# A change to a kernel

A Trainium2 kernel in raw Bass. Each change is traced through the code before it is run; then its result is given, and at the end why.

## The inputs

From the reference program:

~~~python
kernel_name = 'mk_adaln_d1_jaxref_r8_9a4510'
~~~

The reference program's inputs, by name, type and shape:

~~~text
L0_attn_x: float32 [8, 512, 128]
L0_attn_norm_w: float32 [128]
L0_attn_Wq: float32 [64, 128]
L0_attn_Wk: float32 [64, 128]
L0_attn_Wv: float32 [64, 128]
L0_attn_wi_w: float32 [1, 128]
L0_attn_wi_b: float32 [1]
L0_attn_wf_w: float32 [1, 128]
L0_attn_wf_b: float32 [1]
L0_attn_Wo: float32 [64, 128]
L0_attn_bo: float32 [64]
L0_attn_Wout: float32 [128, 64]
L0_ffn_Wr: float32 [128, 8]
L0_ffn_br: float32 [8]
L0_ffn_W1: float32 [8, 128, 256]
L0_ffn_b1: float32 [8, 256]
L0_ffn_W2: float32 [8, 256, 128]
L0_ffn_b2: float32 [8, 128]
L0_c: float32 [8, 128]
L0_wmod: float32 [128, 768]
~~~

## The kernel

This version passes the check below. Parts that the changes do not touch are left out, as marked.

~~~python
import concourse.bass as bass
from concourse import mybir
from contextlib import ExitStack
def adaln_mlstm_moe_kernel(
    nc: bass.Bass,
    x_in: bass.AP,
    norm_w: bass.AP,
    Wq: bass.AP,
    Wk: bass.AP,
    Wv: bass.AP,
    wi_w: bass.AP,
    wi_b: bass.AP,
    wf_w: bass.AP,
    wf_b: bass.AP,
    Wo: bass.AP,
    bo: bass.AP,
    Wout: bass.AP,
    Wr: bass.AP,
    br: bass.AP,
    W1: bass.AP,
    b1: bass.AP,
    W2: bass.AP,
# ... lines 23 to 26 left out
):
# ... lines 28 to 30 left out
    ALU = mybir.AluOpType
    ACT = mybir.ActivationFunctionType
    P = 128
    B, T, D = x_in.shape
    DH = Wq.shape[0]
    E = Wr.shape[1]
    FF = W1.shape[2]
    NT = T // P
    NU = FF // P
    N = E * NU
    LAG = 3
    NMOD = wmod.shape[1] // D
    LN_EPS, RMS_EPS = 1e-5, 1e-6
    SCALE = float(DH) ** -0.5
    FAR = 1e30
    NZ = DH + 2
    NVO = NZ + DH
    NS = DH + 1
    LO = 32
    GK = P
    R_C, R_B1, R_WI, R_WF, R_NORM, R_END = 0, B, B + E * NU, B + E * NU + 1, B + E * NU + 2, B + E * NU + 3
    WIDTH = [T - P * j for j in range(NT)]
    START = [sum(WIDTH[:j]) for j in range(NT)]
    NW = sum(WIDTH)
    CONSTS = 8 + E
    POOL_STEPS = (1, 8, 9, 10, 11, 12, 13, 14, 15)
    LAST_STEPS = (1, 4, 6, 8, 10, 12)
    CHUNKS = ((0, 1), (1, 2), (2, 4), (4, E))
    ctx = ExitStack()
    with ctx:
        def sb(name, shape, dt=fp32):
            return ctx.enter_context(nc.sbuf_tensor(name, shape, dt))
        def sem(name):
            return ctx.enter_context(nc.semaphore(name))
        ident = sb("ident", [P, P])
# ... lines 66 to 79 left out
        w2_raw = sb("w2_raw", [P, E, NU, D])
        b2_raw = sb("b2_raw", [GK, D])
# ... lines 82 to 95 left out
        wout_ga = sb("wout_ga", [DH, B, D])
        w1_hi = sb("w1_hi", [D, E, FF], fp32r)
        w1_lo = sb("w1_lo", [D, E, FF], fp32r)
        w2_hi = sb("w2_hi", [P, E, NU, D], fp32r)
        w2_lo = sb("w2_lo", [P, E, NU, D], fp32r)
        neg_b1 = sb("neg_b1", [P, N])
        b1_sel = sb("b1_sel", [P, N, LO + E])
        b2_hi = sb("b2_hi", [GK, D], fp32r)
        b2_lo = sb("b2_lo", [GK, D], fp32r)
        x_all = sb("x_all", [P, B * T])
        h2_hi = sb("h2_hi", [D, 2 * T], fp32r)
        h2_lo = sb("h2_lo", [D, 2 * T], fp32r)
        gate_rows = sb("gate_rows", [E, T])
        gateT = sb("gateT", [GK, 2 * T], fp32r)
        gate_bc = [sb(f"gate_bc{k}", [P, E, T]) for k in range(2)]
        gates_d = nc.dram_tensor("gates_d", [B, E * T], fp32).ap()
        stats = [sb(f"stats{k}", [P, NT, 6]) for k in range(2)]
        mv = [sb(f"mv{k}", [P, NT, 2]) for k in range(2)]
        var_eps = [sb(f"var_eps{k}", [P, NT]) for k in range(2)]
# ... lines 115 to 124 left out
        qq = sb("qq", [2 * DH, T], fp32r)
        qz = sb("qz", [2 * DH, T], fp32r)
# ... lines 127 to 144 left out
        top_d = sb("top_d", [P, NT])
        top_e2 = sb("top_e2", [P, NT])
        top_s = sb("top_s", [P, NT])
        top_g = sb("top_g", [P, 2, NT])
        gate_a = sb("gate_a", [P, NT, E])
        gate_b = sb("gate_b", [P, NT, E])
        gates = sb("gates", [P, NT, E])
        hg = [sb(f"hg{k}", [P, T]) for k in range(4)]
        hg_hi = [sb(f"hg_hi{k}", [P, T], fp32r) for k in range(4)]
        hg_lo = [sb(f"hg_lo{k}", [P, T], fp32r) for k in range(4)]
        y_sb = sb("y_sb", [D, T])
        bank = [ctx.enter_context(nc.psum_tensor(f"bank{k}", [P, 512], fp32)) for k in range(8)]
        up_bank, gate_bank, y_bank = bank[0:4], bank[3], bank[4]
        bA, bB, bC = bank[5], bank[6], bank[7]
# ... lines 159 to 165 left out
        s_b2 = sem("s_b2")
# ... lines 167 to 178 left out
        s_dve0 = sem("s_dve0")
        s_mods = sem("s_mods")
        s_diag = sem("s_diag")
        s_gab = sem("s_gab")
        s_wga = sem("s_wga")
        s_zero = sem("s_zero")
        s_mask0 = sem("s_mask0")
        s_b1 = sem("s_b1")
        s_b2w = sem("s_b2w")
        s_b2s = sem("s_b2s")
        s_b2z = sem("s_b2z")
        s_b2h = sem("s_b2h")
        s_b2l = sem("s_b2l")
# ... lines 192 to 204 left out
        s_qkT = sem("s_qkT")
        s_kqlo = sem("s_kqlo")
        s_qz = sem("s_qz")
# ... lines 208 to 248 left out
        s_gates = sem("s_gates")
        s_gT = sem("s_gT")
        s_grow = sem("s_grow")
        s_gst = sem("s_gst")
        s_gbc = [sem(f"s_gbc{k}") for k in range(len(CHUNKS))]
        s_ghi = sem("s_ghi")
        s_glo = sem("s_glo")
# ... lines 256 to 265 left out
        def vzo(j, start, stop):
            o = j % 2 * NVO
            return (bA, bB)[j // 2][:, o + start:o + stop]
# ... lines 269 to 271 left out
        def row(ap, b):
            return ap[:, bass.ds(b * T, T)]
        def row2(ap, b):
            return ap[:, b % 2 * T:(b % 2 + 1) * T]
        def bcast(ap, n):
            return ap.unsqueeze(2).to_broadcast([ap.shape[0], ap.shape[1], n])
        def wait_apart(eng, of, value):
            eng.wait_ge(of, value)
        def pool_steps(live):
            return POOL_STEPS if live(N) else LAST_STEPS
        def los(n, by_pool, steps=POOL_STEPS):
            return sum(1 for m in range(n + 1) if (m % N in steps) == by_pool)
        def last_turns(body):
            body(B - 3, True, True, False, lambda n: True)
            body(B - 2, True, False, False, lambda n: True)
            body(B - 1, False, False, False, lambda n: n < N)
        @block.sync
        def _(sp):
            def load_x(b, n, of):
                sp.dma_start(x_all[:, b * T:(b + n) * T].rearrange("p (j d) -> p j d", j=n * NT),
                             x_v[b:b + n].rearrange("b p j d -> p b j d").rearrange("p b j d -> p (b j) d")).then_inc(of, 16)
            sp.dma_start(small_rows[R_C:R_C + B, :], c_in).then_inc(s_small, 16)
            sp.dma_start(small_rows[R_B1:R_WI, :], b1.rearrange("e (u f) -> (e u) f", f=P)).then_inc(s_small, 16)
            sp.dma_start(small_rows[R_WI:R_WF, :], wi_w).then_inc(s_small, 16)
            load_x(0, 1, s_x0)
            sp.dma_start(wout_raw[:, :], Wout).then_inc(s_wqko, 16)
            sp.dma_start(wmod_sb[:, :], wmod).then_inc(s_wmod, 16)
            load_x(1, 1, s_x_row1)
            sp.dma_start(wr_sb[:, :], Wr).then_inc(s_bc, 16)
            sp.dma_start(zb_bc[:, 0:1], wi_b.partition_broadcast(P)).then_inc(s_bc, 16)
            sp.dma_start(zb_bc[:, 1:2], wf_b.partition_broadcast(P)).then_inc(s_bc, 16)
            sp.dma_start(bo_bc[:, :], bo.partition_broadcast(P)).then_inc(s_bc, 16)
            sp.dma_start(br_bc[:, :], br.partition_broadcast(P)).then_inc(s_bc, 16)
            sp.dma_start(w1_raw[:, :, :], W1.rearrange("e h f -> h e f")).then_inc(s_w1, 16)
            sp.dma_start(w2_raw[:, :, :, :].rearrange("f e u h -> f (e u) h"),
                         W2.rearrange("e (u f) h -> f (e u) h", f=P)).then_inc(s_w2, 16)
            sp.dma_start(b2_raw[0:E, :], b2).then_inc(s_b2, 16)
            sp.dma_start(b2_raw[LO:LO + E, :], b2).then_inc(s_b2, 16)
            load_x(2, B - 2, s_x_rest)
            def gates_out(b):
                sp.wait_ge(s_grow, b + 1)
                sp.dma_start(gates_d[b].rearrange("(e t) -> e t", e=E), gate_rows[:, :]).then_inc(s_gst, 16)
                if b >= 2:
                    sp.wait_ge(s_hg, (b - 1) * N)
                sp.wait_ge(s_gst, 16 * (b + 1))
                for k, (lo, hi) in enumerate(CHUNKS):
                    sp.dma_start(gate_bc[b % 2][:, lo:hi, :].rearrange("p e t -> p (e t)"),
                                 gates_d[b, lo * T:hi * T].partition_broadcast(P)).then_inc(s_gbc[k], 16)
            gates_out(0)
            for b in range(B):
                if b + 1 < B:
                    gates_out(b + 1)
                sp.wait_ge(s_o, b + 1)
                sp.dma_start(out_v[bass.ds(b, 1)].rearrange("b p j d -> p (b j) d"),
                             row(x_all, b).rearrange("p (j d) -> p j d", j=NT)).then_inc(s_out, 16)
            sp.wait_ge(s_out, 16 * B)
        @block.gpsimd
        def _(pool):
            g = nc.gpsimd
            pool.dma_start(vo_raw[0:DH, :], Wv).then_inc(s_wvo, 16)
            pool.dma_start(vo_raw[DH:2 * DH, :], Wo).then_inc(s_wvo, 16)
            g.memset(ident[:, :], 0.0).then_inc(s_pool, 1)
            g.memset(tri[:, :], 1.0).then_inc(s_pool, 1)
            g.memset(far[:, :], 0.0).then_inc(s_pool, 1)
            g.memset(minus_half[:, :], -0.5).then_inc(s_const, 1)
            g.memset(qz[0:DH, :].bitcast(fp32), 0.0).then_inc(s_const, 1)
            pool.wait_ge(s_pool, 3)
            g.affine_select(out=ident[:, :], in_=ident[:, :], compare_op=ALU.not_equal, fill=1.0, base=0,
# ... lines 340 to 349 left out
            pool.wait_ge(s_const, CONSTS)
            def norm(k, b, first=False):
                wait_apart(pool, s_mv[k], b + 1)
                g.tensor_scalar(var_eps[k][:, :], mv[k][:, :, 1], LN_EPS, None, ALU.add).then_inc(s_ve[k], 1)
                if k == 0 and not first:
                    wait_apart(pool, s_xT, b)
                g.tensor_tensor(xn[k][:, :, :], row(x_all, b).rearrange("p (j d) -> p j d", j=NT),
                                bcast(mv[k][:, :, 0], D), ALU.subtract).then_inc(s_xc[k], 1)
                pool.wait_ge(s_ve[k], b + 1)
                g.tensor_tensor(rstd[k][:, :], var_eps[k][:, :], minus_half[:, :], ALU.pow).then_inc(s_rs[k], 1)
                pool.wait_ge(s_xc[k], b + 1)
                wait_apart(pool, s_rs[k], b + 1)
                g.tensor_tensor(xn[k][:, :, :], xn[k][:, :, :], bcast(rstd[k][:, :], D), ALU.mult).then_inc(s_xn[k], 1)
            def body(b, end, start, ahead, live):
                m1, m2 = b + 1, b + 2
                for t in range(LAG, N + LAG):
# ... lines 366 to 372 left out
                    if t == 10 and end:
                        pool.wait_ge(s_h2, m1 + 1)
                        pool.wait_ge(s_h2hi, m1 + 1)
                        g.tensor_tensor(row2(h2_lo, m1), h2T[:, :], row2(h2_hi, m1).bitcast(fp32), ALU.subtract).then_inc(s_h2lo, 1)
                    if live(t - 1) and (t - 1) % N in pool_steps(live):
                        k = (t - 1) % 4
                        pool.wait_ge(s_hghi, b * N + t)
                        g.tensor_tensor(hg_lo[k][:, :], hg[k][:, :], hg_hi[k][:, :].bitcast(fp32), ALU.subtract).then_inc(s_lo_pool, 1)
            norm(0, 0, first=True)
            g.memset(b1_sel[:, :, :], 0.0).then_inc(s_mask0, 1)
            g.memset(mask_e[:, :, :], 0.0).then_inc(s_mask0, 1)
            pool.wait_ge(s_mask0, 2)
            g.affine_select(out=mask_e[:, :, :], in_=mask_e[:, :, :], compare_op=ALU.not_equal, fill=1.0, base=0,
                            pattern=[[1, E], [0, NU], [-1, E]], channel_multiplier=0).then_inc(s_mask0, 1)
            body(-2, False, True, True, lambda n: False)
            body(-1, True, True, True, lambda n: n >= N)
# ... lines 389 to 392 left out
        def _(act):
            a = nc.scalar
            act.dma_start(small_rows[R_WF:R_NORM, :], wf_w).then_inc(s_small, 16)
            act.dma_start(small_rows[R_NORM:R_END, :], norm_w.rearrange("(a n) -> a n", a=1)).then_inc(s_small, 16)
            act.dma_start(qk_raw[0:DH, :], Wq).then_inc(s_wqko, 16)
            act.dma_start(qk_raw[DH:2 * DH, :], Wk).then_inc(s_wqko, 16)
            act.wait_ge(s_cols, 1)
            a.activation(tanh_c[:, :], cols[:, R_C:R_C + B], ACT.Tanh, scale=0.5).then_inc(s_tanhc, 1)
            act.wait_ge(s_mods, 1)
            act.wait_ge(s_dve0, 3)
            def weights(p, j):
                last = a.activation(ew[:, START[j]:START[j] + P], mb[:, j, :], ACT.Exp, bias=a_col[:, j:j + 1], scale=-1.0)
                if j < NT - 1:
                    last = a.activation(ew[:, START[j] + P:START[j] + WIDTH[j]], bB[:, P * (j + 1):T],
                                        ACT.Exp, bias=a_col[:, j:j + 1], scale=-1.0)
                last.then_inc(s_E, 1)
            def body(b, end, start, ahead, live, weights_hi=False):
                m1, m2 = b + 1, b + 2
                for t in range(LAG, N + LAG):
                    if t == 10 and end:
                        a.activation(row2(h2_hi, m1), bC[:, :], ACT.Identity, bias=mods[:, 3, bass.ds(m1, 1)],
                                     scale=mods[:, 4, bass.ds(m1, 1)]).then_inc(s_h2hi, 1)
                    if t == 7 and start:
                        act.wait_ge(s_qk, m2 + 1)
                        a.activation(kk[DH:2 * DH, :], bB[DH:2 * DH, :], ACT.Copy)
                        a.activation(qq[0:DH, :], bB[0:DH, :], ACT.Copy).then_inc(s_qkT, 1)
                    if live(t - 1):
                        k = (t - 1) % 4
                        act.wait_ge(s_hg, b * N + t)
                        a.activation(hg_hi[k][:, :], hg[k][:, :], ACT.Copy).then_inc(s_hghi, 1)
                    if weights_hi and t == 7:
                        act.wait_ge(s_w1, 16)
                        a.activation(w1_hi[:, :, :], w1_raw[:, :, :], ACT.Copy).then_inc(s_whi, 1)
                        act.wait_ge(s_w2, 16)
                        a.activation(w2_hi[:, :, :, :], w2_raw[:, :, :, :], ACT.Copy).then_inc(s_whi, 1)
                    if t == 4 and end:
                        act.wait_ge(s_hhT, m1 + 1)
                        a.activation(hhT[:, :], bB[0:DH, :], ACT.Copy).then_inc(s_hhc, 1)
                    if t == 5 and start:
                        act.wait_ge(s_xT, m2 + 1)
                        a.activation(hT[:, :], bA[:, :], ACT.Identity, bias=mods[:, 0, bass.ds(m2, 1)],
                                     scale=mods[:, 1, bass.ds(m2, 1)]).then_inc(s_hT, 1)
# ... lines 435 to 437 left out
                    if t == 8 and start:
                        a.activation(h_ga[:, :], hT[:, :], ACT.Copy, scale=mods[:, 2, bass.ds(m2, 1)]).then_inc(s_hga, 1)
                    if t == 9 and end:
                        act.wait_ge(s_x2T, m1 + 1)
                        a.activation(h2T[:, :], bC[:, :], ACT.Identity, bias=mods[:, 3, bass.ds(m1, 1)],
                                     scale=mods[:, 4, bass.ds(m1, 1)]).then_inc(s_h2, 1)
                    if t == 10 and start:
                        act.wait_ge(s_zo, m2 + 1)
                        a.activation(th[:, :, :], zo[:, :, :], ACT.Tanh, scale=0.5).then_inc(s_th, 1)
                    if t == 12 and end:
                        act.wait_ge(s_td, m1 + 1)
                        a.activation(top_e2[:, :], top_d[:, :], ACT.Exp).then_inc(s_te, 1)
                    if start and t in (14, 15, 16):
                        if t == 14:
                            act.wait_ge(s_mask, m2 + 1)
                        if t == 16:
                            weights(m2, 3)
                        weights(m2, t - 14)
                    if t == N - 2 and end:
                        act.wait_ge(s_gT, m1 + 1)
                        if m1 >= 1:
                            act.wait_ge(s_gst, 16 * m1)
                        a.activation(gate_rows[:, :], gate_bank[0:E, :], ACT.Copy).then_inc(s_grow, 1)
                        a.activation(row2(gateT, m1)[0:E, :], gate_bank[0:E, :], ACT.Copy).then_inc(s_ghi, 1)
                if live(N - 1):
                    act.wait_ge(s_dn, b * N + N)
                    a.activation(y_sb[:, :], y_bank[:, :], ACT.Copy, scale=mods[:, 5, bass.ds(b, 1)]).then_inc(s_ysb, 1)
            body(-2, False, True, True, lambda n: False, weights_hi=True)
            body(-1, True, True, True, lambda n: n >= N)
            for b in range(B - 3):
# ... lines 468 to 470 left out
        def _(dve):
            v = nc.vector
            def norm_stats(k, b):
                for j in range(NT):
                    last = v.bn_stats(stats[k][:, j, :], x_all[:, bass.ds(b * T + j * P, P)])
                last.then_inc(s_st[k], 1)
            def norm_aggr(k, b):
                wait_apart(dve, s_st[k], b + 1)
                for j in range(NT):
                    last = v.bn_aggr(mv[k][:, j, :], stats[k][:, j, :])
                last.then_inc(s_mv[k], 1)
            v.memset(gateT[:, :].bitcast(fp32), 0.0).then_inc(s_zero, 1)
            dve.wait_ge(s_colsT, 1)
            v.tensor_copy(cols[:, :], bank[0][:, 0:R_END]).then_inc(s_cols, 1)
            dve.wait_ge(s_tanhc, 1)
            v.scalar_tensor_tensor(silu_c[:, :], tanh_c[:, :], 1.0, cols[:, R_C:R_C + B], ALU.add, ALU.mult).then_inc(s_silu, 1)
            dve.wait_ge(s_x0, 16)
            norm_stats(0, 0)
# ... lines 489 to 494 left out
            v.tensor_scalar(wvzo[:, NZ:NVO], bank[2][:, DH:2 * DH], nw, None, ALU.mult)
            v.tensor_copy(woutT[:, :], bank[3][0:DH, 0:D]).then_inc(s_proj, 1)
            dve.wait_ge(s_mod, 1)
            md = bank[4][:, 0:NMOD * B].rearrange("p (m b) -> p m b", m=NMOD)
# ... lines 499 to 515 left out
            def row_diag():
                dve.wait_ge(s_dve0, 3)
                v.tensor_tensor(diag_ga[:, :, :], ident[:, :].unsqueeze(1).to_broadcast([P, B, D]),
                                bcast(mods[:, 2, :], D), ALU.mult).then_inc(s_diag, 1)
            def row_weights():
                dve.wait_ge(s_gab, 2)
                for n in range(2):
                    v.scalar_tensor_tensor(wout_ga[:, 4 * n:4 * n + 4, :],
                                           bank[n][0:DH, :].rearrange("p (b d) -> p b d", b=4), 0.5,
                                           woutT[:, :].unsqueeze(1).to_broadcast([DH, 4, D]),
                                           ALU.mult, ALU.mult).then_inc(s_wga, 1)
            def b1_parts():
                dve.wait_ge(s_mask0, 3)
                v.tensor_scalar(neg_b1[:, :], cols[:, R_B1:R_WI], -1.0, None, ALU.mult)
                for o in (0, LO):
                    last = v.tensor_tensor(b1_sel[:, :, o:o + E], mask_e[:, :, :], bcast(cols[:, R_B1:R_WI], E), ALU.mult)
                last.then_inc(s_b1, 1)
            def b2_parts():
                dve.wait_ge(s_b2w, 1)
                dve.wait_ge(s_b2, 32)
                for o in (0, LO):
                    last = v.tensor_tensor(b2_raw[o:o + E, :], b2_raw[o:o + E, :], bank[2][o:o + E, 0:D], ALU.add)
                last.then_inc(s_b2s, 1)
                v.memset(b2_hi[:, :].bitcast(fp32), 0.0)
                v.memset(b2_lo[:, :].bitcast(fp32), 0.0).then_inc(s_b2z, 1)
                dve.wait_ge(s_b2z, 1)
                dve.wait_ge(s_b2s, 1)
                v.tensor_copy(b2_hi[0:E, :], b2_raw[0:E, :])
                v.tensor_copy(b2_hi[LO:LO + E, :], b2_raw[LO:LO + E, :]).then_inc(s_b2h, 1)
                dve.wait_ge(s_b2h, 1)
                v.tensor_tensor(b2_lo[0:E, :], b2_raw[0:E, :], b2_hi[0:E, :].bitcast(fp32), ALU.subtract).then_inc(s_b2l, 1)
            def weights_lo(n, q):
                raw, hi, lo = ((w1_raw, w1_hi, w1_lo), (w2_raw, w2_hi, w2_lo))[n]
                dve.wait_ge(s_whi, n + 1)
                v.tensor_tensor(lo[:, 2 * q:2 * q + 2], raw[:, 2 * q:2 * q + 2], hi[:, 2 * q:2 * q + 2].bitcast(fp32),
                                ALU.subtract).then_inc(s_wlo, 1)
            def scores_times_weights(m, j):
                src = (bC[:, 0:T], bA[:, 0:WIDTH[1]], bC[:, 0:WIDTH[2]], bA[:, WIDTH[1]:T])[j]
                dve.wait_ge(s_E, m * NT + (1, 2, 4, 3)[j])
                dve.wait_ge(s_S, m * NT + (1, 3, 4, 3)[j])
                w = ew[:, START[j]:START[j] + WIDTH[j]]
                v.tensor_tensor(w, w, src, ALU.mult).then_inc(s_P, 1)
            def body(b, end, start, ahead, live, first=False):
                m1, m2 = b + 1, b + 2
                def middle(t):
                    if end:
                        if t == 3:
                            dve.wait_ge(s_den, m1 * 2 + 2)
                            v.reciprocal(rden[:, :], den[:, :]).then_inc(s_rd, 1)
                        if t == 6:
                            wait_apart(dve, s_x1, m1 + 1)
                            norm_stats(1, m1)
                        if t == 11:
                            dve.wait_ge(s_lgp, m1 + 1)
                            v.tensor_tensor(lg[:, :, :], bC[:, 0:NT * E].rearrange("p (j e) -> p j e", j=NT),
                                            br_bc[:, :].unsqueeze(1).to_broadcast([P, NT, E]), ALU.add).then_inc(s_lg, 1)
                        if t == 12:
                            dve.wait_ge(s_mx, m1 + 1)
                            v.tensor_tensor(top_d[:, :], mx[:, :, 1], mx[:, :, 0], ALU.subtract).then_inc(s_td, 1)
                            for j in range(NT):
                                last = v.max_index(ix[:, j, :], mx[:, j, :], lg[:, j, :])
                            last.then_inc(s_ix, 1)
                        if t == 13:
                            dve.wait_ge(s_te, m1 + 1)
                            v.tensor_scalar(top_s[:, :], top_e2[:, :], 1.0, None, ALU.add).then_inc(s_ts, 1)
                            dve.wait_ge(s_ix, m1 + 1)
                            v.tensor_tensor(gate_a[:, :, :], iota_b, ix[:, :, 0:1].to_broadcast([P, NT, E]), ALU.is_equal)
                            v.tensor_tensor(gate_b[:, :, :], iota_b, ix[:, :, 1:2].to_broadcast([P, NT, E]), ALU.is_equal)
                    if start:
                        if t == 7:
                            dve.wait_ge(s_qkT, m2 + 1)
                            v.tensor_tensor(kk[0:DH, :], bB[DH:2 * DH, :], kk[DH:2 * DH, :].bitcast(fp32), ALU.subtract)
                            v.tensor_tensor(qq[DH:2 * DH, :], bB[0:DH, :], qq[0:DH, :].bitcast(fp32), ALU.subtract).then_inc(s_kqlo, 1)
                        if t == 8:
                            v.tensor_copy(qz[DH:2 * DH, :], qq[0:DH, :]).then_inc(s_qz, 1)
                        if t == 9:
                            dve.wait_ge(s_rms, m2 + 1)
                            v.tensor_tensor(rms2[:, :], rms[:, :], rms[:, :], ALU.mult).then_inc(s_rms2, 1)
                            v.reciprocal(rms_inv[:, :], rms[:, :])
                            v.tensor_copy(vs[:, :, DH], rms[:, :])
                    if ahead and t == 4:
                        norm_stats(0, b + 3)
                def after(t):
                    if end:
# ... lines 600 to 602 left out
                        if t == 5:
                            dve.wait_ge(s_x1p, m1 + 1)
                            v.tensor_tensor(row(x_all, m1), row(x_all, m1), bC[:, :], ALU.add).then_inc(s_x1, 1)
                        if t == 6:
                            norm_aggr(1, m1)
# ... lines 608 to 615 left out
                    if end and t == 13:
                        dve.wait_ge(s_g1, m1 + 1)
                        v.tensor_tensor(top_g[:, 1, :], top_g[:, 0, :], top_e2[:, :], ALU.mult).then_inc(s_g2, 1)
                        v.tensor_tensor(gate_a[:, :, :], gate_a[:, :, :], bcast(top_g[:, 0, :], E), ALU.mult)
                        dve.wait_ge(s_g2, m1 + 1)
                        v.tensor_tensor(gate_b[:, :, :], gate_b[:, :, :], bcast(top_g[:, 1, :], E), ALU.mult).then_inc(s_gab2, 1)
                        dve.wait_ge(s_gab2, m1 + 1)
                        v.tensor_tensor(gates[:, :, :], gate_a[:, :, :], gate_b[:, :, :], ALU.add).then_inc(s_gates, 1)
                    if start:
                        if t == 7:
                            dve.wait_ge(s_ms, m2 + 1)
                            v.tensor_scalar(ms_eps[:, :], bA[:, 0:NT], RMS_EPS, None, ALU.add).then_inc(s_mse, 1)
                        if t == 9:
                            dve.wait_ge(s_vz, m2 + 1)
# ... lines 630 to 638 left out
                            wait_apart(dve, s_z, m2 + 1)
                            v.tensor_tensor_scan(zp[:, :], ones[:, 0:NT - 1], zg[:, 0:NT - 1, 1], 0.0, ALU.mult, ALU.add).then_inc(s_zp, 1)
                            dve.wait_ge(s_rms2, m2 + 1)
                            for h in range(2):
# ... lines 643 to 645 left out
                        if t == 11:
                            dve.wait_ge(s_F, m2 + 1)
                            v.tensor_tensor(a_col[:, :], zg[:, :, 0], bA[:, F0:F0 + NT], ALU.subtract).then_inc(s_a, 1)
                        if t == 12:
                            dve.wait_ge(s_aT, m2 + 1)
                            v.tensor_tensor_scan(m_row[0:1, :], bA[0:1, :], neg_row[0:1, :], -3e38, ALU.max, ALU.max).then_inc(s_M, 1)
                        if t == 13:
                            dve.wait_ge(s_Mb, m2 + 1)
                            v.tensor_tensor(mb[:, :, :], bB[:, :].rearrange("p (j t) -> p j t", j=NT),
                                            far[:, :].unsqueeze(1).to_broadcast([P, NT, P]), ALU.add).then_inc(s_mask, 1)
                        if t in (14, 15):
                            scores_times_weights(m2, t - 14)
# ... lines 658 to 664 left out
                for t in range(LAG, N + LAG):
                    if live(t):
                        n, k = t % N, t % 4
                        own = b if t < N else b + 1
                        if n in [NU * lo for lo, hi in CHUNKS]:
                            dve.wait_ge(s_gbc[[NU * lo for lo, hi in CHUNKS].index(n)], 16 * (own + 1))
                        dve.wait_ge(s_up, b * N + (t + 1))
                        v.scalar_tensor_tensor(hg[k][:, :], up_bank[n % 4][:, :], neg_b1[:, n:n + 1],
                                               gate_bc[own % 2][:, n // NU, :], ALU.max, ALU.mult).then_inc(s_hg, 1)
                    if t == N - 1 and end:
                        dve.wait_ge(s_ghi, m1 + 1)
                        v.tensor_tensor(row2(gateT, m1)[LO:LO + E, :], gate_rows[:, :],
                                        row2(gateT, m1)[0:E, :].bitcast(fp32), ALU.subtract).then_inc(s_glo, 1)
                    middle(t)
                    if live(t - 1) and (t - 1) % N not in pool_steps(live):
                        k = (t - 1) % 4
                        dve.wait_ge(s_hghi, b * N + t)
                        v.tensor_tensor(hg_lo[k][:, :], hg[k][:, :], hg_hi[k][:, :].bitcast(fp32), ALU.subtract).then_inc(s_lo_dve, 1)
                    after(t)
                    if first and t == 6:
# ... lines 685 to 700 left out
                    dve.wait_ge(s_den, m2 * 2 + 1)
                    v.scalar_tensor_tensor(den[:, :], pv[:, :, DH], -1.0, den[:, :], ALU.mult, ALU.max).then_inc(s_den, 1)
                if live(N - 1):
                    dve.wait_ge(s_yT, b + 1)
                    v.tensor_tensor(row(x_all, b), row(x_all, b), bC[:, :], ALU.add).then_inc(s_o, 1)
            F0 = 8
            pv = bA[:, 0:NT * NS].rearrange("p (j n) -> p j n", j=NT)
            vz = [k[:, 0:2 * NVO].rearrange("p (j n) -> p j n", j=2) for k in (bA, bB)]
            iota_b = iota_e[:, :].unsqueeze(1).to_broadcast([P, NT, E])
            dve.wait_ge(s_bc, 80)
            dve.wait_ge(s_x_row1, 16)
            body(-2, False, True, True, lambda n: False, first=True)
            dve.wait_ge(s_x_rest, 16)
# ... lines 714 to 718 left out
        def _(pe):
            t_ = nc.tensor
            pe.wait_ge(s_const, 3)
            pe.wait_ge(s_small, 80)
            t_.transpose(bank[0][:, 0:R_END], small_rows[:, :], ident[0:R_END, 0:R_END]).then_inc(s_colsT, 1)
            pe.wait_ge(s_wqko, 48)
            pe.wait_ge(s_wvo, 32)
            t_.transpose(bank[1][:, 0:2 * DH], qk_raw[:, :], ident[:, :])
            t_.transpose(bank[2][:, 0:2 * DH], vo_raw[:, :], ident[:, :])
            t_.transpose(bank[3][0:DH, 0:D], wout_raw[:, :], ident[:, :]).then_inc(s_wT, 1)
            pe.wait_ge(s_silu, 1)
            pe.wait_ge(s_wmod, 16)
# ... lines 731 to 735 left out
            def row_weights(n):
                pe.wait_ge(s_diag, 1)
                t_.matmul(bank[n][:, :], ones[:, :], diag_ga[:, 4 * n:4 * n + 4, :].rearrange("p b d -> p (b d)"),
                          start=True, stop=True).then_inc(s_gab, 1)
            def scores(j, dst):
                t_.matmul(dst, kk[:, j * P:(j + 1) * P], qq[:, j * P:T], start=True, stop=False)
                t_.matmul(dst, kk[:, j * P:(j + 1) * P], qz[:, j * P:T], start=False, stop=True).then_inc(s_S, 1)
            def chain(b, end, start, t):
                m1, m2 = b + 1, b + 2
# ... lines 745 to 762 left out
                if start:
# ... lines 764 to 770 left out
                    if t == 6:
                        pe.wait_ge(s_hT, m2 + 1)
                        t_.matmul(bB[:, :], wqk[:, :], hT[:, :], start=True, stop=True).then_inc(s_qk, 1)
                    if t == 7:
                        pe.wait_ge(s_sq, m2 + 1)
# ... lines 776 to 784 left out
                if start:
                    if t == 11:
# ... lines 787 to 789 left out
                        F = bA[:, F0:F0 + NT]
                        t_.matmul(F, tri[:, :], zg[:, :, 1], start=True, stop=False, skip_group_check=True)
                        pe.wait_ge(s_zp, m2 + 1)
                        t_.matmul(F[:, 1:NT], ones[:, :], zp[:, :], start=False, stop=True, skip_group_check=True).then_inc(s_F, 1)
                    if t == 12:
                        pe.wait_ge(s_a, m2 + 1)
# ... lines 796 to 798 left out
                        if end:
                            pe.wait_ge(s_lg, m1 + 1)
                        pe.wait_ge(s_qz, m2 + 1)
                        scores(0, bC[:, 0:T])
                    if t == 13:
                        pe.wait_ge(s_zo, m2 + 1)
                        pe.wait_ge(s_M, m2 + 1)
                        t_.matmul(bB[:, :], ones[0:1, :], m_row[0:1, :], start=True, stop=True).then_inc(s_Mb, 1)
                    if t == 14:
                        scores(1, bA[:, 0:WIDTH[1]])
# ... lines 809 to 819 left out
            def keep_busy(n):
                for _ in range(n):
                    t_.matmul(bank[3][:, 0:P], ident[:, :], ones[:, :], start=True, stop=True)
            def body(b, end, start, ahead, live, first=False, opening=False):
                for t in range(LAG, N + LAG):
# ... lines 825 to 828 left out
                    if live(t):
# ... lines 830 to 834 left out
                            pe.wait_ge(s_h2lo, 1)
                        if t == N and not opening:
                            pe.wait_ge(s_h2lo, own + 1)
                        if b * N + t >= 4:
                            pe.wait_ge(s_hg, b * N + (t - 3))
                        if t == N - 1 and end:
                            pe.wait_ge(s_ghi, b + 2)
                        w_hi, w_lo = (w[:, e, u * P:(u + 1) * P] for w in (w1_hi, w1_lo))
                        hx, hl, dst = row2(h2_hi, own), row2(h2_lo, own), up_bank[n % 4][:, :]
                        t_.matmul(dst, w_hi, hx, start=True, stop=False)
                        t_.matmul(dst, w_lo, hx, start=False, stop=False)
                        t_.matmul(dst, w_hi, hl, start=False, stop=True).then_inc(s_up, 1)
                    if live(t - LAG):
                        n, k = (t - LAG) % N, (t - LAG) % 4
                        e, u = divmod(n, NU)
                        w_hi, w_lo = w2_hi[:, e, u, :], w2_lo[:, e, u, :]
                        pe.wait_ge(s_hghi, b * N + (n + 1))
                        t_.matmul(y_bank[:, :], w_hi, hg_hi[k][:, :], start=n == 0, stop=False)
                        t_.matmul(y_bank[:, :], w_lo, hg_hi[k][:, :], start=False, stop=False)
                        if n == 0:
                            pe.wait_ge(s_glo, b + 1)
                            t_.matmul(y_bank[:, :], b2_hi[:, :], row2(gateT, b), start=False, stop=False)
                            t_.matmul(y_bank[:, :], b2_lo[:, :], row2(gateT, b), start=False, stop=False)
                        if n in pool_steps(live):
                            pe.wait_ge(s_lo_pool, b * los(N - 1, True) + los(n, True, pool_steps(live)))
                        else:
                            pe.wait_ge(s_lo_dve, b * los(N - 1, False) + los(n, False, pool_steps(live)))
                        t_.matmul(y_bank[:, :], w_hi, hg_lo[k][:, :], start=False, stop=n == N - 1).then_inc(s_dn, 1)
                    if t == N - 2 and end:
                        pe.wait_ge(s_gates, b + 2)
                        if live(N - 5):
                            pe.wait_ge(s_hg, b * N + (N - 4))
                        for k in range(NT):
                            last = t_.transpose(gate_bank[0:E, k * P:(k + 1) * P], gates[:, k, :], ident[:, :])
                        last.then_inc(s_gT, 1)
                    if t == 9 and start:
                        wait_apart(pe, s_kqlo, b + 3)
                        pe.wait_ge(s_mse, b + 3)
                        for j in range(NT):
                            last = t_.matmul(vzo(j, 0, NVO), hT[:, j * P:(j + 1) * P], wvzo[:, :], start=True, stop=True)
# ... lines 875 to 881 left out
                    if first and t in (8, 10):
                        row_weights((t - 8) // 2)
                    if first and t == 12:
                        pe.wait_ge(s_b1, 1)
                        pe.wait_ge(s_w2, 16)
                        for n in range(N):
                            last = t_.matmul(bank[2][0:LO + E, 0:D], b1_sel[:, n, :], w2_raw[:, n // NU, n % NU, :],
                                             start=n == 0, stop=n == N - 1)
                        last.then_inc(s_b2w, 1)
                if live(N - 1):
                    pe.wait_ge(s_ysb, b + 1)
                    for k in range(NT):
                        last = t_.transpose(bC[:, k * P:(k + 1) * P], y_sb[:, k * P:(k + 1) * P], ident[:, :])
# ... lines 895 to 898 left out
            pe.wait_ge(s_zero, 1)
            pe.wait_ge(s_b2l, 1)
            body(-1, True, True, True, lambda n: n >= N, opening=True)
            for b in range(B - 3):
                body(b, True, True, True, lambda n: True)
            last_turns(body)
_INS = ["L0_attn_x", "L0_attn_norm_w", "L0_attn_Wq", "L0_attn_Wk", "L0_attn_Wv", "L0_attn_wi_w", "L0_attn_wi_b",
        "L0_attn_wf_w", "L0_attn_wf_b", "L0_attn_Wo", "L0_attn_bo", "L0_attn_Wout", "L0_ffn_Wr", "L0_ffn_br",
        "L0_ffn_W1", "L0_ffn_b1", "L0_ffn_W2", "L0_ffn_b2", "L0_c", "L0_wmod"]
def kernel(**inputs):
# ... lines 909 to 914 left out
    for name in _INS:
        a = _np.ascontiguousarray(inputs[name])
        arrays[f"in_{name}_dram"] = a
        args.append(nc.dram_tensor(f"in_{name}_dram", a.shape, _mybir.dt.from_np(a.dtype), kind="ExternalInput").ap())
    shape = inputs["L0_attn_x"].shape
    args.append(nc.dram_tensor("out_0_dram", shape, _mybir.dt.float32, kind="ExternalOutput").ap())
# ... lines 921 to 924 left out
~~~

## The check

Each version is built for the chip and then run in the instruction-level simulator with its race detector on. The run must end, and the outputs must be finite and agree with the reference within bounds. A version can fail by a data race, a semaphore race, a deadlock, NaN or inf, wrong values, a read of memory that it has not written, or a refusal by the build. The simulator fills memory that was never written with NaN and refuses most reads of bytes that still belong to an earlier tile. The race detector takes semaphore waits and drains, with what follows from them, as order. Queue order serves between TensorE's matmuls and transposes, except in the row-tile case below; on another engine it does not order a compute instruction's write after an earlier compute instruction's read, whatever the distance. It also counts as data races, when nothing orders them, two engines on one PSUM bank and 32-partition quadrant, reads included; two matmuls from different row tiles of one tiling mode into one bank and quadrant; and two Pool instructions in which different Q7 cores both read or both write the same 16 partitions, the cores being counted from each operand's start partition. A wait on an engine's compute instruction covers its earlier compute instructions. Most reads of SBUF or PSUM bytes last written under another tensor's name are refused, padding included.

## Change 1, to the kernel above

~~~diff
--- before.py
+++ after.py
@@ -46,7 +46,7 @@
     NZ = DH + 2
     NVO = NZ + DH
     NS = DH + 1
-    LO = 32
+    LO, LO2 = 32, 64
     GK = P
     R_C, R_B1, R_WI, R_WF, R_NORM, R_END = 0, B, B + E * NU, B + E * NU + 1, B + E * NU + 2, B + E * NU + 3
     WIDTH = [T - P * j for j in range(NT)]
@@ -99,13 +99,12 @@
         w2_hi = sb("w2_hi", [P, E, NU, D], fp32r)
         w2_lo = sb("w2_lo", [P, E, NU, D], fp32r)
         neg_b1 = sb("neg_b1", [P, N])
-        b1_sel = sb("b1_sel", [P, N, LO + E])
-        b2_hi = sb("b2_hi", [GK, D], fp32r)
-        b2_lo = sb("b2_lo", [GK, D], fp32r)
+        b1_sel = sb("b1_sel", [P, N, LO2 + E])
+        b2_parts3 = sb("b2_parts3", [GK, D], fp32r)
         x_all = sb("x_all", [P, B * T])
         h2_hi = sb("h2_hi", [D, 2 * T], fp32r)
         h2_lo = sb("h2_lo", [D, 2 * T], fp32r)
-        gate_rows = sb("gate_rows", [E, T])
+        gate_rows = sb("gate_rows", [LO2 + E, T])
         gateT = sb("gateT", [GK, 2 * T], fp32r)
         gate_bc = [sb(f"gate_bc{k}", [P, E, T]) for k in range(2)]
         gates_d = nc.dram_tensor("gates_d", [B, E * T], fp32).ap()
@@ -148,7 +147,7 @@
         top_g = sb("top_g", [P, 2, NT])
         gate_a = sb("gate_a", [P, NT, E])
         gate_b = sb("gate_b", [P, NT, E])
-        gates = sb("gates", [P, NT, E])
+        gates = sb("gates", [P, NT, LO2 + LO])
         hg = [sb(f"hg{k}", [P, T]) for k in range(4)]
         hg_hi = [sb(f"hg_hi{k}", [P, T], fp32r) for k in range(4)]
         hg_lo = [sb(f"hg_lo{k}", [P, T], fp32r) for k in range(4)]
@@ -182,6 +181,7 @@
         s_gab = sem("s_gab")
         s_wga = sem("s_wga")
         s_zero = sem("s_zero")
+        s_gz = sem("s_gz")
         s_mask0 = sem("s_mask0")
         s_b1 = sem("s_b1")
         s_b2w = sem("s_b2w")
@@ -307,10 +307,11 @@
                          W2.rearrange("e (u f) h -> f (e u) h", f=P)).then_inc(s_w2, 16)
             sp.dma_start(b2_raw[0:E, :], b2).then_inc(s_b2, 16)
             sp.dma_start(b2_raw[LO:LO + E, :], b2).then_inc(s_b2, 16)
+            sp.dma_start(b2_raw[LO2:LO2 + E, :], b2).then_inc(s_b2, 16)
             load_x(2, B - 2, s_x_rest)
             def gates_out(b):
                 sp.wait_ge(s_grow, b + 1)
-                sp.dma_start(gates_d[b].rearrange("(e t) -> e t", e=E), gate_rows[:, :]).then_inc(s_gst, 16)
+                sp.dma_start(gates_d[b].rearrange("(e t) -> e t", e=E), gate_rows[0:E, :]).then_inc(s_gst, 16)
                 if b >= 2:
                     sp.wait_ge(s_hg, (b - 1) * N)
                 sp.wait_ge(s_gst, 16 * (b + 1))
@@ -416,6 +417,7 @@
                         act.wait_ge(s_qk, m2 + 1)
                         a.activation(kk[DH:2 * DH, :], bB[DH:2 * DH, :], ACT.Copy)
                         a.activation(qq[0:DH, :], bB[0:DH, :], ACT.Copy).then_inc(s_qkT, 1)
+                        a.activation(qz[DH:2 * DH, :], bB[0:DH, :], ACT.Copy).then_inc(s_qz, 1)
                     if live(t - 1):
                         k = (t - 1) % 4
                         act.wait_ge(s_hg, b * N + t)
@@ -447,18 +449,21 @@
                     if t == 12 and end:
                         act.wait_ge(s_td, m1 + 1)
                         a.activation(top_e2[:, :], top_d[:, :], ACT.Exp).then_inc(s_te, 1)
+                    if t == N - 2 and end:
+                        act.wait_ge(s_gT, m1 + 1)
+                        if m1 >= 1:
+                            act.wait_ge(s_gst, 16 * m1)
+                            act.wait_ge(s_glo, m1)
+                        a.activation(gate_rows[:, :], gate_bank[0:LO2 + E, :], ACT.Copy).then_inc(s_grow, 1)
                     if start and t in (14, 15, 16):
                         if t == 14:
                             act.wait_ge(s_mask, m2 + 1)
                         if t == 16:
                             weights(m2, 3)
                         weights(m2, t - 14)
-                    if t == N - 2 and end:
-                        act.wait_ge(s_gT, m1 + 1)
-                        if m1 >= 1:
-                            act.wait_ge(s_gst, 16 * m1)
-                        a.activation(gate_rows[:, :], gate_bank[0:E, :], ACT.Copy).then_inc(s_grow, 1)
-                        a.activation(row2(gateT, m1)[0:E, :], gate_bank[0:E, :], ACT.Copy).then_inc(s_ghi, 1)
+                    if t == N - 1 and end:
+                        act.wait_ge(s_grow, m1 + 1)
+                        a.activation(row2(gateT, m1)[0:LO2 + E, :], gate_rows[:, :], ACT.Copy).then_inc(s_ghi, 1)
                 if live(N - 1):
                     act.wait_ge(s_dn, b * N + N)
                     a.activation(y_sb[:, :], y_bank[:, :], ACT.Copy, scale=mods[:, 5, bass.ds(b, 1)]).then_inc(s_ysb, 1)
@@ -479,6 +484,7 @@
                 for j in range(NT):
                     last = v.bn_aggr(mv[k][:, j, :], stats[k][:, j, :])
                 last.then_inc(s_mv[k], 1)
+            v.memset(gates[:, :, :], 0.0).then_inc(s_gz, 1)
             v.memset(gateT[:, :].bitcast(fp32), 0.0).then_inc(s_zero, 1)
             dve.wait_ge(s_colsT, 1)
             v.tensor_copy(cols[:, :], bank[0][:, 0:R_END]).then_inc(s_cols, 1)
@@ -527,23 +533,24 @@
             def b1_parts():
                 dve.wait_ge(s_mask0, 3)
                 v.tensor_scalar(neg_b1[:, :], cols[:, R_B1:R_WI], -1.0, None, ALU.mult)
-                for o in (0, LO):
+                for o in (0, LO, LO2):
                     last = v.tensor_tensor(b1_sel[:, :, o:o + E], mask_e[:, :, :], bcast(cols[:, R_B1:R_WI], E), ALU.mult)
                 last.then_inc(s_b1, 1)
             def b2_parts():
                 dve.wait_ge(s_b2w, 1)
-                dve.wait_ge(s_b2, 32)
-                for o in (0, LO):
+                dve.wait_ge(s_b2, 48)
+                for o in (0, LO, LO2):
                     last = v.tensor_tensor(b2_raw[o:o + E, :], b2_raw[o:o + E, :], bank[2][o:o + E, 0:D], ALU.add)
                 last.then_inc(s_b2s, 1)
-                v.memset(b2_hi[:, :].bitcast(fp32), 0.0)
-                v.memset(b2_lo[:, :].bitcast(fp32), 0.0).then_inc(s_b2z, 1)
+                v.memset(b2_parts3[:, :].bitcast(fp32), 0.0).then_inc(s_b2z, 1)
                 dve.wait_ge(s_b2z, 1)
                 dve.wait_ge(s_b2s, 1)
-                v.tensor_copy(b2_hi[0:E, :], b2_raw[0:E, :])
-                v.tensor_copy(b2_hi[LO:LO + E, :], b2_raw[LO:LO + E, :]).then_inc(s_b2h, 1)
+                for o in (0, LO, LO2):
+                    last = v.tensor_copy(b2_parts3[o:o + E, :], b2_raw[o:o + E, :])
+                last.then_inc(s_b2h, 1)
                 dve.wait_ge(s_b2h, 1)
-                v.tensor_tensor(b2_lo[0:E, :], b2_raw[0:E, :], b2_hi[0:E, :].bitcast(fp32), ALU.subtract).then_inc(s_b2l, 1)
+                v.tensor_tensor(b2_parts3[LO2:LO2 + E, :], b2_raw[LO2:LO2 + E, :], b2_parts3[LO2:LO2 + E, :].bitcast(fp32),
+                                ALU.subtract).then_inc(s_b2l, 1)
             def weights_lo(n, q):
                 raw, hi, lo = ((w1_raw, w1_hi, w1_lo), (w2_raw, w2_hi, w2_lo))[n]
                 dve.wait_ge(s_whi, n + 1)
@@ -586,8 +593,6 @@
                             dve.wait_ge(s_qkT, m2 + 1)
                             v.tensor_tensor(kk[0:DH, :], bB[DH:2 * DH, :], kk[DH:2 * DH, :].bitcast(fp32), ALU.subtract)
                             v.tensor_tensor(qq[DH:2 * DH, :], bB[0:DH, :], qq[0:DH, :].bitcast(fp32), ALU.subtract).then_inc(s_kqlo, 1)
-                        if t == 8:
-                            v.tensor_copy(qz[DH:2 * DH, :], qq[0:DH, :]).then_inc(s_qz, 1)
                         if t == 9:
                             dve.wait_ge(s_rms, m2 + 1)
                             v.tensor_tensor(rms2[:, :], rms[:, :], rms[:, :], ALU.mult).then_inc(s_rms2, 1)
@@ -620,7 +625,8 @@
                         dve.wait_ge(s_g2, m1 + 1)
                         v.tensor_tensor(gate_b[:, :, :], gate_b[:, :, :], bcast(top_g[:, 1, :], E), ALU.mult).then_inc(s_gab2, 1)
                         dve.wait_ge(s_gab2, m1 + 1)
-                        v.tensor_tensor(gates[:, :, :], gate_a[:, :, :], gate_b[:, :, :], ALU.add).then_inc(s_gates, 1)
+                        v.tensor_tensor(gates3, gate_a[:, :, :].unsqueeze(2).to_broadcast([P, NT, 3, E]),
+                                        gate_b[:, :, :].unsqueeze(2).to_broadcast([P, NT, 3, E]), ALU.add).then_inc(s_gates, 1)
                     if start:
                         if t == 7:
                             dve.wait_ge(s_ms, m2 + 1)
@@ -671,10 +677,10 @@
                         dve.wait_ge(s_up, b * N + (t + 1))
                         v.scalar_tensor_tensor(hg[k][:, :], up_bank[n % 4][:, :], neg_b1[:, n:n + 1],
                                                gate_bc[own % 2][:, n // NU, :], ALU.max, ALU.mult).then_inc(s_hg, 1)
-                    if t == N - 1 and end:
+                    if t == N + 1 and end:
                         dve.wait_ge(s_ghi, m1 + 1)
-                        v.tensor_tensor(row2(gateT, m1)[LO:LO + E, :], gate_rows[:, :],
-                                        row2(gateT, m1)[0:E, :].bitcast(fp32), ALU.subtract).then_inc(s_glo, 1)
+                        v.tensor_tensor(row2(gateT, m1)[LO:LO + E, :], gate_rows[LO:LO + E, :],
+                                        row2(gateT, m1)[LO:LO + E, :].bitcast(fp32), ALU.subtract).then_inc(s_glo, 1)
                     middle(t)
                     if live(t - 1) and (t - 1) % N not in pool_steps(live):
                         k = (t - 1) % 4
@@ -704,6 +710,7 @@
                     dve.wait_ge(s_yT, b + 1)
                     v.tensor_tensor(row(x_all, b), row(x_all, b), bC[:, :], ALU.add).then_inc(s_o, 1)
             F0 = 8
+            gates3 = gates[:, :, :].rearrange("p j (c w) -> p j c w", c=3)[:, :, :, 0:E]
             pv = bA[:, 0:NT * NS].rearrange("p (j n) -> p j n", j=NT)
             vz = [k[:, 0:2 * NVO].rearrange("p (j n) -> p j n", j=2) for k in (bA, bB)]
             iota_b = iota_e[:, :].unsqueeze(1).to_broadcast([P, NT, E])
@@ -838,7 +845,7 @@
                         if b * N + t >= 4:
                             pe.wait_ge(s_hg, b * N + (t - 3))
                         if t == N - 1 and end:
-                            pe.wait_ge(s_ghi, b + 2)
+                            pe.wait_ge(s_grow, b + 2)
                         w_hi, w_lo = (w[:, e, u * P:(u + 1) * P] for w in (w1_hi, w1_lo))
                         hx, hl, dst = row2(h2_hi, own), row2(h2_lo, own), up_bank[n % 4][:, :]
                         t_.matmul(dst, w_hi, hx, start=True, stop=False)
@@ -853,8 +860,7 @@
                         t_.matmul(y_bank[:, :], w_lo, hg_hi[k][:, :], start=False, stop=False)
                         if n == 0:
                             pe.wait_ge(s_glo, b + 1)
-                            t_.matmul(y_bank[:, :], b2_hi[:, :], row2(gateT, b), start=False, stop=False)
-                            t_.matmul(y_bank[:, :], b2_lo[:, :], row2(gateT, b), start=False, stop=False)
+                            t_.matmul(y_bank[:, :], b2_parts3[:, :], row2(gateT, b), start=False, stop=False)
                         if n in pool_steps(live):
                             pe.wait_ge(s_lo_pool, b * los(N - 1, True) + los(n, True, pool_steps(live)))
                         else:
@@ -865,7 +871,7 @@
                         if live(N - 5):
                             pe.wait_ge(s_hg, b * N + (N - 4))
                         for k in range(NT):
-                            last = t_.transpose(gate_bank[0:E, k * P:(k + 1) * P], gates[:, k, :], ident[:, :])
+                            last = t_.transpose(gate_bank[0:LO2 + E, k * P:(k + 1) * P], gates[:, k, 0:LO2 + E], ident[:, :])
                         last.then_inc(s_gT, 1)
                     if t == 9 and start:
                         wait_apart(pe, s_kqlo, b + 3)
@@ -885,7 +891,7 @@
                         pe.wait_ge(s_b1, 1)
                         pe.wait_ge(s_w2, 16)
                         for n in range(N):
-                            last = t_.matmul(bank[2][0:LO + E, 0:D], b1_sel[:, n, :], w2_raw[:, n // NU, n % NU, :],
+                            last = t_.matmul(bank[2][0:LO2 + E, 0:D], b1_sel[:, n, :], w2_raw[:, n // NU, n % NU, :],
                                              start=n == 0, stop=n == N - 1)
                         last.then_inc(s_b2w, 1)
                 if live(N - 1):
~~~

### Trace

1. Hunks in order.
- `LO, LO2 = 32, 64`: new constant.
- `b1_sel` widened to `LO2 + E`; `b2_hi` and `b2_lo` replaced by `b2_parts3`; `gate_rows` becomes `[LO2 + E, T]`.
- `gates` becomes `[P, NT, LO2 + LO]`; new semaphore `s_gz`.
- SP: a third load into `b2_raw[LO2:LO2 + E]`; `gates_out` sends `gate_rows[0:E, :]`.
- ACT, t == 7: a new copy of `bB[0:DH]` into `qz[DH:2 * DH]` with `s_qz`.
- ACT, t == N - 2: the gate copy moves before `weights`, takes 72 rows and gains a wait on `s_glo`; the `gateT` copy moves to t == N - 1 and reads `gate_rows`.
- DVE: memset of `gates`; `b1_parts` and `b2_parts` take three offsets; the `qz` copy is removed; the gates add writes three copies; the gate low part moves to t == N + 1.
- PE: at t == N - 1 it waits on `s_grow` rather than `s_ghi`; one bias matmul instead of two; transposes and the b1 matmul give 72 rows.

2. Sizes. The steps reach 15, `CHUNKS` ends at E, and `row_weights` covers 2 groups of 4 rows, which fits N = 16, NU = 2, E = 8, B = 8, NT = 4, T = 512, DH = 64. The loop `range(LAG, N + LAG)` is t = 3..18, so t == N + 1 = 17 is reached. SBUF growth per partition is about 2 KiB for `b1_sel`, 1.4 KiB for `gates`, minus 0.5 KiB for b2: small.

3. b2 and b1. Is each byte written before it is read? Pool memsets all of `b1_sel`, and DVE fills columns 0, 32 and 64 onward. The matmul writes `bank[2][0:72, 0:D]`, and DVE reads rows 0..7, 32..39 and 64..71 after `s_b2w`. `s_b2` 48 matches three DMAs of 16. `b2_parts3` is zeroed, `s_b2z` is waited on, three copies follow, then `s_b2h` orders the in-place subtraction at 64. PE waits `s_b2l`. Closed.

4. Bias arithmetic. `gateT` rows 0, 32 and 64 hold high, low and high gates; `b2_parts3` holds high, high and low bias. The product is hi·hi + lo·hi + hi·lo, the same three terms as before. Gap rows are zero on both sides: `gates` is memset, the `gates3` add writes only 3 × E columns, and rows 72..127 of `gateT` come from its memset. Closed.

5. `s_gz` has no printed waiter. Is the memset of `gates` unordered with the later add? DVE's copy into `cols` follows the memset and increments `s_cols`; ACT waits on it and increments `s_tanhc`; DVE waits `s_tanhc`. That chain orders the overwrite. PE's `pe.wait_ge(s_zero, 1)` is on the next DVE instruction and covers the memset too. The add has free dims NT, 3, E, three of them, which agrees with the three 3-D patterns the Trainium skill gives for this layout (page on DVE scalar operands). Closed.

6. Gate rows on ACT. At t = 14 of body b, m1 = b + 1. For m1 = 1 the wait `s_glo` >= 1 is on the low part of batch 0, issued by DVE at t = 17 of body(-1). For m1 = 7 the value is 7, from body 5. That wait covers DVE's read of `gate_rows[LO:LO + E, :]` and, through DVE's `s_ghi` wait, ACT's own read. `s_gst` 16·m1 covers the DMA read. `gateT` two batches back was read by PE before the transposes that raise `s_gT`. Closed.

7. Can ACT's earlier wait on `s_gT` close a cycle? PE's transposes at t = 14 need `s_gates` (DVE t = 13) and `s_hg` b·N + 12, and the down step n = 11 before them needs `s_hghi` b·N + 12 and a low part from t = 12. None needs `weights(m2, 0)`. Parts of `chain` are left out; the printed `scores(1, ...)` at t = 14 needs no `s_E`. No cycle in printed lines.

8. Bank 3 reuse. `gate_bank` is `bank[3]`. ACT now reads it only in the copy that raises `s_grow`; PE's up step n = 15 waits `s_grow` >= b + 2 = m1 + 1. The next copy reads SBUF. The low part at t = 17 has both inputs starting at partition 32, one quadrant. Closed.

9. The `qz` copy. ACT at t = 7:
`a.activation(qq[0:DH, :], bB[0:DH, :], ACT.Copy).then_inc(s_qkT, 1)`
`a.activation(qz[DH:2 * DH, :], bB[0:DH, :], ACT.Copy).then_inc(s_qz, 1)`
Is the destination safe? The earlier reader of `qz` is PE's `scores` of batch m2 - 1, issued before the matmul that raises `s_qk` m2 + 1, which ACT waits on; PE waits `s_qz` before `scores(0, ...)`. The destination closes.

10. Is the source safe? bB is `bank[6]`, and `bB[0:DH]` is partitions 0..63, quadrants 0 and 1. DVE at t = 7 runs `dve.wait_ge(s_qkT, m2 + 1)`, then a subtraction reading `bB[DH:2 * DH, :]` (quadrants 2, 3), then `v.tensor_tensor(qq[DH:2 * DH, :], bB[0:DH, :], ...)` (quadrants 0, 1). The value m2 + 1 comes from the `qq` copy, which precedes the `qz` copy. A wait on an engine's compute instruction covers its earlier compute instructions, not the later one.

11. Does anything else order the two reads? On the first trip, body(-2), m2 = 0: DVE passes at `s_qkT` = 1 and never waits on `s_qz` in these lines; ACT's `qz` copy waits on nothing from DVE's `s_kqlo`. A middle trip, m2 = 4, has the same shape with value 5, as does the last, m2 = 7 with 8. The intervening DVE subtraction gives only time. Before the change, the `qz` copy was on DVE and read `qq` in SBUF, so ACT had finished with bB when `s_qkT` rose.

12. Both accesses are reads; does that excuse them? The Trainium skill's PSUM page says ScalarE and VectorE on one bank and quadrant at once raise `PSUM_COLLISION`, read against read included, and the check counts it as a race. The suspicion stands: an unordered ACT read and DVE read of bank 6, quadrants 0 and 1.

13. Weighing. The b2 merge, the three-way gates and the moved gate waits hold on the printed lines. The `qz` copy from PSUM is unordered with DVE's `qq` low part on every batch, starting in body(-2), before any gate work. It is independent of schedule for a detector that takes only waits and drains, with what follows from them, as order between two engines. The forecast is a data race, as a PSUM bank conflict on bB.

Verdict before the run: it fails with a data race (chance of passing: 4 in 100).

### Result

The version failed with a data race.

~~~text
PsumBankConflict: PSUM bank conflict (core 0): DVE READ(bank6) and the earlier Activation READ(bank6) both use PSUM bank 6, partitions 0-31, and nothing orders them: the earlier instruction is Activation instruction #10 and engine DVE is only synchronized with Activation instructions through #9.
Prior Instruction I-513 : ACT Activation out=[dt.float32r@qz_set+32768:[[512, 64], [1, 512]]] in=[dt.float32@bank6_set:[[512, 64], [1, 512]], 0, 1, 0] func=ActivationFunctionType.Copy  update:S[s_qz]++1
Current Instruction I-1088 : DVE TensorTensor out=[dt.float32r@qq_set+32768:[[512, 64], [1, 512]]] in=[dt.float32@bank6_set:[[512, 64], [1, 512]], dt.float32@qq_set:[[512, 64], [1, 512]]] op=AluOpType.subtract  update:S[s_kqlo]++1
~~~

## Trying a fix

Steps 10 and 11 found this. I-513 is the ACT `qz` copy, instruction #10. I-1088 is the DVE `qq` low part, ordered only through #9, the `qq` copy. Both read bank6 partitions 0-31. The later read needs a wait on `s_qz`.

~~~diff
--- before.py
+++ after.py
@@ -593,4 +593,5 @@
                             dve.wait_ge(s_qkT, m2 + 1)
                             v.tensor_tensor(kk[0:DH, :], bB[DH:2 * DH, :], kk[DH:2 * DH, :].bitcast(fp32), ALU.subtract)
+                            dve.wait_ge(s_qz, m2 + 1)
                             v.tensor_tensor(qq[DH:2 * DH, :], bB[0:DH, :], qq[0:DH, :].bitcast(fp32), ALU.subtract).then_inc(s_kqlo, 1)
                         if t == 9:
~~~

`s_qz` rises once per batch, so m2 + 1 counts exactly this copy. The copy waits on nothing DVE does after this point, so no cycle arises. PE's `s_kqlo` wait at t == 9 now also covers the `qz` copy before bB is overwritten. The first DVE subtraction reads quadrants 2 and 3, apart from the copy. The remaining risk is a second fault in the moved gate waits or in left-out lines. Chance of passing: 88 in 100.

The patched version passed the check.

The run confirms that a wait on `s_qz` before DVE's read of `bB[0:DH, :]` is enough for the check; the patched version was not run on a chip. This cures the fault and keeps the whole change. The overlap it rules out, of the `qz` copy with the `qq` low part, is the collision itself. The `kk` low part, on quadrants 2 and 3, stays before the wait. Another place to mend is the `qz` copy, which could read `qq[0:DH, :]` after a wait on `s_qkT`.

## Why change 1 failed

The rule that decides the case is in the check and in the Trainium skill's PSUM page: two engines' reads of one bank and quadrant need an order, just as a read and a write do.

In the kernel before the change, the `qz` copy ran on DVE from `qq` in SBUF, so ACT's last printed bB read at t == 7 was the one that raised `s_qkT`.

A run on a chip could go wrong: the page says overlapping ScalarE and VectorE reads raise `PSUM_COLLISION` and mostly return wrong data. Whether these two overlap in time was not run.

The trace in hindsight. The forecast before the run was right, and steps 10 to 12 decided it. The waits that step 6 rests on, on `s_glo`, `s_ghi` and `s_gst`, are all printed.

Step 7 rested partly on left-out lines of `chain` and said so. The patched version leaves the merged bias matmul, the moved gate waits and the 72-row transposes as they were, and it passes the check with them in place.

To carry over. When a PSUM read is added on one engine after the instruction whose semaphore releases another engine onto the same bank and quadrant, check that this wait or another one orders the added read too, even when both accesses only read.
